# A change to a kernel

A Trainium2 kernel in raw Bass. Each change is traced through the code before it is run; then its result is given, and at the end why.

## The inputs

From the reference program:

~~~python
kernel_name = 'mk_sandwich_d1_jaxref_r2_826f98'
_drawn_inputs = setup_inputs
def setup_inputs(seed: int=0):
    np.random.seed(seed)
    _w = jnp.asarray
    def _L0_attn_setup():
        import math
        import jax, jax.numpy as jnp
        import numpy as np
        N_HEAD = 16
        STEP_DIM = 4
        def _make_mask(T):
            m = jnp.tril(jnp.ones((T, T), dtype=jnp.float32))
            cols = jnp.arange(T)
            keep_col = cols % STEP_DIM != STEP_DIM - 1
            return m * keep_col[None, :].astype(jnp.float32)
        key = jax.random.key(seed)
        ks = jax.random.split(key, 9)
        B, T, C = (2, 1024, 512)
        s = 1.0 / math.sqrt(C)
        return {'x': jax.random.normal(ks[0], (B, T, C), dtype=jnp.float32), 'Wq': jax.random.normal(ks[1], (C, C), dtype=jnp.float32) * s, 'bq': jnp.zeros((C,), dtype=jnp.float32), 'Wk': jax.random.normal(ks[2], (C, C), dtype=jnp.float32) * s, 'bk': jnp.zeros((C,), dtype=jnp.float32), 'Wv': jax.random.normal(ks[3], (C, C), dtype=jnp.float32) * s, 'bv': jnp.zeros((C,), dtype=jnp.float32), 'Wp': jax.random.normal(ks[4], (C, C), dtype=jnp.float32) * s, 'bp': jnp.zeros((C,), dtype=jnp.float32)}
    _L0_attn_in = _L0_attn_setup()
    def _L0_ffn_setup():
        import jax, jax.numpy as jnp
        import numpy as np
        NUM_OPS, B, T, D = (8, 8, 256, 512)
        key = jax.random.key(seed)
        k1, k2, k3, k4 = jax.random.split(key, 4)
        x = jax.random.normal(k1, (B, T, D), dtype=jnp.float32)
        W = jax.random.normal(k2, (NUM_OPS, D, D), dtype=jnp.float32) * 0.02
        b = jnp.zeros((NUM_OPS, D), dtype=jnp.float32)
        logits = 0.001 * jax.random.normal(k3, (NUM_OPS,), dtype=jnp.float32)
        u = jax.random.uniform(k4, (NUM_OPS,), dtype=jnp.float32, minval=1e-06, maxval=1.0 - 1e-06)
        return {'x': x, 'W': W, 'b': b, 'logits': logits, 'u': u}
    _L0_ffn_in = _L0_ffn_setup()
    _d = {'L0_attn_x': _L0_attn_in['x'], 'L0_attn_Wq': _L0_attn_in['Wq'], 'L0_attn_bq': _L0_attn_in['bq'], 'L0_attn_Wk': _L0_attn_in['Wk'], 'L0_attn_bk': _L0_attn_in['bk'], 'L0_attn_Wv': _L0_attn_in['Wv'], 'L0_attn_bv': _L0_attn_in['bv'], 'L0_attn_Wp': _L0_attn_in['Wp'], 'L0_attn_bp': _L0_attn_in['bp'], 'L0_ffn_W': _L0_ffn_in['W'], 'L0_ffn_b': _L0_ffn_in['b'], 'L0_ffn_logits': _L0_ffn_in['logits'], 'L0_ffn_u': _L0_ffn_in['u']}
    _x0 = _d['L0_attn_x']
    _d['L0_attn_x'] = jax.random.normal(jax.random.fold_in(jax.random.key(seed), 1), (4, 2048, 512), dtype=_x0.dtype)
    del _x0
    return _d
def setup_inputs(seed=0):
    import zlib
    import numpy as np
    out = dict(_drawn_inputs(seed))
    spreads = {'L0_attn_bq': (0.0, 0.1),
     'L0_attn_bk': (0.0, 0.1),
     'L0_attn_bv': (0.0, 0.1),
     'L0_attn_bp': (0.0, 0.1),
     'L0_ffn_b': (0.0, 0.1)}
    factors = {}
    for name, (base, spread) in spreads.items():
        noise = np.random.default_rng([zlib.crc32(name.encode()), seed]).standard_normal(out[name].shape)
        drawn = base * np.exp(spread * noise) if base else spread * noise
        out[name] = jnp.asarray(drawn.astype(out[name].dtype))
    for name, factor in factors.items():
        out[name] = (out[name] * factor).astype(out[name].dtype)
    return out
~~~

## The kernel

This version passes the check below. Parts that the changes do not touch are left out, as marked.

~~~python
import concourse.bass as bass
from concourse import mybir
from contextlib import ExitStack
def on_pe(j, sb):
    return sb >= 3 * j or sb % 3 == 1
def chunks(w):
    out, at = [], 0
    while w - at > 512:
        n = min(512, w - at - 96)
        out.append((at, n))
        at += n
    out.append((at, w - at))
    return out
def added(j):
    return [s for s in range(1, 3 * j) if not on_pe(j, s)]
def sum_blocks(j):
    return [s for s in range(j > 0, 3 * j + 1) if on_pe(j, s)] + (["acc"] if j else []) + [3 * j + 1, 3 * j + 2]
def p_blocks(NB, NJ):
    buf, first, before, held = {}, {}, {}, {}
    last, acc = 2, 0
    for u in range(NB * NJ):
        for g in range(4):
# ... lines 23 to 32 left out
class Order:
    LAG = {"pe": 120, "act": 180, "dve": 120, "gp": 100, "sp": 2600, "hbm": 0}
    BANKS = 6
    MOST = {"psW": 2, "psM": 3, "psS": 4}
    TURNS = {"open": 1, "SC2": 1, "QKH": 2, "XP": 2, "XTF": 2, "MHL": 2, "MROW": 2,
             "XR": 3, "SC": 1}
    def __init__(self, NB, NJ):
        self.NJ, self.NU = NJ, NB * NJ
        self.P_WAS = p_blocks(NB, NJ)[2]
        self.steps, self.bank, self.emptier = {}, {}, {}
        self.startup()
        for u in range(self.NU):
            self.front(u)
            self.attend(u)
            self.finish(u)
        self.pe, self.act, self.dve, self.gp, self.sp, self.hbm = ([] for _ in range(6))
        self.run()
    def add(self, engine, rank, ns, name, needs=(), takes=()):
        self.steps[engine, *name] = (rank, ns, needs, takes)
    def startup(self):
        add = self.add
        add("dve", -100, 1200, ("consts",))
        add("act", -100, 2600, ("load_w",))
        for i, n in enumerate((1, 0, 2, 3)):
            add("hbm", -100 + i, 2700, ("land", n), [("act", "load_w")])
        add("sp", -99, 1400, ("load_g",), [("sp", "load_x", 0, 3)])
        add("sp", -98, 7000, ("load_b",), [("sp", "load_g")])
        add("dve", -99, 200, ("ident",), [("sp", "load_g"), ("dve", "consts")])
        add("act", -98, 5400, ("kconst",), [("dve", "consts")])
        add("sp", -80, 1950, ("kcopy",), [("act", "kconst")])
        add("dve", -86, 400, ("choose", 0), [("sp", "load_g")])
        add("act", -86, 4500, ("choose",), [("dve", "choose", 0)])
        add("dve", -86, 900, ("choose", 1), [("act", "choose")])
        add("sp", -86, 2500, ("load_e",), [("dve", "choose", 1), ("sp", "load_b")])
        add("hbm", 0, 2700, ("land", 4), [("sp", "load_e")])
        for n, at in enumerate((-89, -90, -88, 0.1, 0.15)):
            add("dve", at, 2250, ("wmax", n), [("hbm", "land", n), ("dve", "consts")])
        add("dve", -87, 300, ("bmax",), [("sp", "load_b"), ("dve", "consts")])
        for n, at in enumerate((-87, 0.2)):
            add("gp", at, 1200, ("allmax", n), [("dve", "bmax"), ("dve", "scales", 0)][n:n + 1]
                + [("dve", "wmax", i) for i in ((0, 1, 2), (3, 4))[n]])
            add("dve", at, (3000, 1200)[n], ("scales", n), [("gp", "allmax", n), ("dve", "choose", 1)])
        for n, at in ((1, -60), (0, -59), (2, -58), (3, 0.3), (4, 0.4)):
            add("act", at, 2400 if n < 2 else 2000, ("whigh", n), [("dve", "scales", int(n > 2))])
            add("dve", at, 2400, ("wlow", n), [("act", "whigh", n)])
        add("dve", 0.3, 500, ("fold", 0), [("dve", "ident"), ("sp", "load_b")])
        add("pe", 0.3, 3500, ("fold",), [("dve", "fold", 0), ("hbm", "land", 3)], [("psW", ("dve", "fold", 1))])
        add("dve", 0.3, 600, ("fold", 1), [("pe", "fold"), ("sp", "load_b")])
        add("dve", 0.5, 3200, ("fold", 2), [("dve", "fold", 1), ("dve", "wlow", 3), ("dve", "wlow", 4)])
    def moments(self, k, u, r, rank, after):
        self.add("dve", rank, 1060, ("stats", k, u, r), after)
        self.add("gp", rank, 600, ("rstd", k, u, r), [("dve", "stats", k, u, r), ("dve", "consts")])
    def turn(self, k, u, r, rank, after, before=()):
        add = self.add
        add("dve", rank, 340, ("cast", k, u, r), after, [("XP", ("pe", "turn", k, u, r))])
        add("gp", rank, 1115, ("low", k, u, r), [("dve", "cast", k, u, r)])
        add("pe", rank, 600, ("turn", k, u, r), [("gp", "low", k, u, r), ("dve", "ident"), *before],
            [("psW", ("act", "unturn", k, u, r)), ("open", ("pe", "turn", k, u, r))])
    def project(self, job, rank, n, ns, needs):
        for kt in range(4):
            self.add("pe", rank, 3 * n / 2.4 + (220 if kt == 3 and job[0] in "pf" else 10), ("proj", job, kt),
                     [("pe", "proj", job, kt - 1)] if kt else needs,
                     [] if kt else [("psW", ("act", "evac", job)), ("open", ("pe", "proj", job, 3))])
        self.add("act", rank, ns, ("evac", job), [("pe", "proj", job, 3)],
                 [("SC2", ("gp", "rest", job))] if job[0] in "qk" else [])
    def front(self, u):
        add, NJ, j = self.add, self.NJ, u % self.NJ
        s = 4 * u
        used = [("pe", "proj", job, 3) for job in self.users(u - 1)] if u else []
# ... lines 102 to 108 left out
        turned = [("act", "unturn", 1, u, r) for r in range(4)]
        for mt in range(4):
            for which in "kq":
# ... lines 112 to 118 left out
                self.project(job, at, n, 575 if which == "k" else 890,
                             turned + used + [("dve", "wlow", 0 if which == "q" else 1)])
# ... lines 121 to 128 left out
    def users(u):
        return [(w, u, m) for w in "kq" for m in range(4)] + [("v", u, a) for a in range(3)]
    def attend(self, u):
        add, j = self.add, u % self.NJ
        last = 3 * j + 2
        for g in range(4):
# ... lines 135 to 150 left out
            for sb in range(last + 1):
# ... lines 152 to 154 left out
                for a in range(4):
# ... lines 156 to 159 left out
                    held = [("dve", "wlow", n) for n in range(3)]
# ... lines 161 to 184 left out
    def last_use(self, u, g, sb, a):
        j = u % self.NJ
        if sb in sum_blocks(j):
            return "pe", "sum", u, g, sb
        return ("pe", "sum", u, g, "acc") if sb == 0 else ("gp", "add", u, g, sb, a)
    def finish(self, u):
        add, s = self.add, 4 * u + 4
# ... lines 192 to 224 left out
        turns, through = {t: [] for t in self.TURNS}, {}
        held = [(None, None)] * self.BANKS
        def place(t):
            if sum(kind == t and until not in through for kind, until in held) == self.MOST[t]:
                return None
            empty = [(through.get(until, 0), b) for b, (_, until) in enumerate(held) if until is None or until in through]
            return min(empty)[1] if empty else None
        def can(t):
            if t in self.MOST:
                return place(t) is not None
            return len(turns[t]) < self.TURNS[t] or turns[t][-self.TURNS[t]] in through
# ... lines 236 to 276 left out
    def __init__(self, e):
        self.e, self.seen = e, {}
    def wait_ge(self, sem, value):
        if self.seen.get(sem.name, 0) < value:
            self.e.wait_ge(sem, value)
            self.seen[sem.name] = value
def sandwich_block(nc, x, Wq, bq, Wk, bk, Wv, bv, Wp, bp, Wf, bf, logits, uni, cf, cb, out):
# ... lines 284 to 288 left out
    ALU = mybir.AluOpType
    ACT = mybir.ActivationFunctionType
    AX = mybir.AxisListType
    RMAX = bass.bass_isa.ReduceOp.max
    NB, T, C = x.shape
    H, D = 16, 32
    NJ = T // 512
    NU = NB * NJ
    MW = 176
    T0 = (0, 168, 336)
    EPS = 1e-5
    XS = 256.0
    SM = float(2.0 ** 15)
    ctx = ExitStack()
    with ctx:
        def sb(name, shape, dt):
            return ctx.enter_context(nc.sbuf_tensor(name, shape, dt))
        WH = sb("WH", [128, 5, 4, 512], F16)
        WL = sb("WL", [128, 5, 4, 512], F16)
        KST = sb("KST", [128, H, 384 * NJ], F16)
        QST = sb("QST", [128, H, 512], F16)
        V = sb("V", [128, 3 * (NJ + 1), 512], F32)
        XB = sb("XB", [128, 4, 512], F32)
        XT = sb("XT", [128, 8, 512], F16)
        XTH, XTL = XT[:, 0:4, :], XT[:, 4:8, :]
        XP = sb("XP", [128, 2, 2, 512], F16)
        XF = sb("XF", [128, 2, 8, 128], F16)
        QKH = sb("QKH", [128, 2, 512], F16)
        QKL = sb("QKL", [128, 2, 512], F16)
        SC = sb("SC", [128, 3, 512], F32)
        RS = sb("RS", [128, 16], F32)
        P = sb("P", [128, 3, 4, 512], F32)
        OTH = sb("OTH", [128, 4, 512], F16)
        OTL = sb("OTL", [128, 4, 512], F16)
        YX = sb("YX", [128, 4, 512], F32)
        XR = sb("XR", [128, 3, 512], F32)
        R3 = sb("R3", [128, 2, 512], BF16)
        ONB = sb("ONB", [128, 128], BF16)
        RC = sb("RC", [128, 2], F32)
        IDF = V[:, 13, 0:128]
        IDH = sb("IDH", [128, 128], F16)
        CB = sb("CB", [128, 128 + 96 + 3 * MW], BF16)
        ONES = sb("ONES", [128, 32], F32)
        MP = sb("MP", [128, NJ, 4, 4, 4], F32)
        MX = sb("MX", [128, 2, 4, 4], F32)
        MHL = sb("MHL", [128, 2, 4, 2, 4], F16)
        MROW = sb("MROW", [8, 2, 512], F16)
        STA = sb("STA", [128, 4, 4, 6], F32)
        MV = sb("MV", [128, 4, 4, 2], F32)
        RR = sb("RR", [128, 4, 3, 4], F32)
        NHALF = sb("NHALF", [128, 1], F32)
        BIA = sb("BIA", [128, 3, 4], F32)
        BIS = sb("BIS", [128, 2, 4], F32)
        WM = sb("WM", [128, 8], F32)
        WMA = sb("WMA", [128, 8], F32)
        PW = sb("PW", [128, 8], F32)
        BD = sb("BD", [128, 3], F32)
        SW = sb("SW", [128, 8], F32)
        SS = sb("SS", [128, 3], F32)
        CO = sb("CO", [128, 8], F32)
        EX = sb("EX", [128, 2], F32)
        G8 = XR[0:1, 0, 0:80].rearrange("p (k n) -> p k n", n=8)
        GI = XR[0:1, 1, 0:8].bitcast(U32)
        g8 = lambda k: G8[0:1, k, :]
        IDB = CB[:, 0:128]
        MASKM = CB[:, 128:224]
        MASKT = [CB[:, 224 + MW * i:224 + MW * (i + 1)] for i in range(3)]
        def heads_in(w, a):
            return w.rearrange("p k (m a d) -> p (k m) a d", m=4, a=4)[:, :, a, :]
        def heads_apart(w, n, a):
            return w[:, n, :, :].rearrange("p k (m d a) -> p (k m) d a", m=4, a=4)[:, :, :, a]
        stage = [P[:, 0, :, :], P[:, 1, :, :], P[:, 2, :, :], V[:, 3:7, :], V[:, 7:11, :]]
        BVB = V[:, 13, :].rearrange("p (k n) -> p k n", k=4)
        ROUND = V[0:65, 14, 0:256].bitcast(BF16)
        acc = ctx.enter_context(nc.psum_tensor("acc", [128, 6, 512], F32))
        psO = ctx.enter_context(nc.psum_tensor("psO", [128, 512], F32))
        psU = ctx.enter_context(nc.psum_tensor("psU", [128, 512], F32))
        order = Order(NB, NJ)
        def sem(name):
            return ctx.enter_context(nc.semaphore(name))
        p_w, p_m, p_qk, p_pv, p_u = (sem(n) for n in ("p_w", "p_m", "p_qk", "p_pv", "p_u"))
        a_p, a_k, a_w, a_e, a_o, a_m, a_t, a_q, a_v, a_y = (
            sem(n) for n in ("a_p", "a_k", "a_w", "a_e", "a_o", "a_m", "a_t", "a_q", "a_v", "a_y"))
        v_p, v_c, v_w, v_f, v_ln, v_n, v_q, v_m, v_o = (
            sem(n) for n in ("v_p", "v_c", "v_w", "v_f", "v_ln", "v_n", "v_q", "v_m", "v_o"))
        g_c, g_ln, g_p, g_q, g_s, g_o, g_r = (sem(n) for n in ("g_c", "g_ln", "g_p", "g_q", "g_s", "g_o", "g_r"))
        d_k, d_cf, d_cb, d_lg, d_lu, d_b, d_bp, d_bf = (
            sem(n) for n in ("d_k", "d_cf", "d_cb", "d_lg", "d_lu", "d_b", "d_bp", "d_bf"))
        d_w = [sem(f"d_w{n}") for n in range(5)]
# ... lines 378 to 380 left out
        d_qk = {w: [sem(f"d_{w}{m}") for m in range(4)] for w in "qk"}
        d_m = [sem(f"d_m{g}") for g in range(4)]
        READY, IDH_AT, FOLDED = 7, 8, 19
        BIAS = 9 * 16
        def counted(steps, signals):
            total, value = {}, {}
            for s in steps:
                name, n = signals(s)
                if n:
                    total[name] = total.get(name, 0) + n
                    value[s] = total[name]
            return value
        PE = counted(order.pe, lambda s: {
            "proj": ("w", int(s[0] == "proj" and s[2] == 3)), "turn": ("w", 1), "fold": ("w", 1), "peak": ("m", 1),
            "shift": ("m", 1), "score": ("qk", 1), "pv": ("pv", 1), "sum": ("u", 1)}[s[0]])
        AC = counted(order.act, lambda s: ({"q": ("q", 2), "k": ("q", 1), "v": ("v", 1), "p": ("y", 1),
                                            "f": ("y", 1)}[s[1][0]] if s[0] == "evac" else
                                           {"load_w": (None, 0), "choose": ("p", 4), "kconst": ("k", 1),
# ... lines 399 to 401 left out
        DV = counted(order.dve, lambda s: {
            "choose": ("p", 4 if s[-1] else 2), "consts": ("c", 7), "ident": ("c", 1), "wmax": ("p", 1), "bmax": ("p", 3),
            "scales": ("p", 7 if s[-1] else 19), "wlow": ("w", 4 if s[-1] in (0, 1) else 1),
            "fold": ("f", 17 if s[-1] == 2 else 1), "stats": ("ln", 4), "norm": ("n", 1), "cast": ("n", 1),
            "high": ("q", 1), "peak": ("m", 1), "peaks": ("m", 3), "invert": ("o", 3)}[s[0]])
        GP = counted(order.gp, lambda s: {
            "allmax": ("c", 1), "rstd": ("ln", 1), "low": ("p", 1), "rest": ("q", 1), "add": ("s", 1),
            "scale": ("o", 1), "olow": ("o", 1), "add_x": ("r", 1), "add_y": ("r", 1)}[s[0]])
        staged = max(DV["wlow", n] for n in range(3))
# ... lines 411 to 417 left out
        def bank(*step):
            return acc[:, order.bank[step], :]
        def emptied(engine, *step):
            if engine == "dve":
                return {"peak": v_m, "fold": v_f}[step[0]], DV[step]
            if step[0] == "evac":
                return {"q": a_q, "k": a_q, "v": a_v, "p": a_y, "f": a_y}[step[1][0]], AC[step]
            return {"exp": a_e, "shift": a_m, "unturn": a_t}[step[0]], AC[step]
        def scored(u, g):
            return max(PE["score", u, g, s_, a] for s_ in range(3 * (u % NJ) + 3) for a in range(4))
        def projected(u):
            return max(PE["proj", x, 3] for x in Order.users(u))
        def turned(u):
            return max(AC["unturn", 1, u, r] for r in range(4))
        def valued(u):
            return max(AC["evac", ("v", u, a)] for a in range(3))
        def exped(u, g, sb_):
            return max(AC["exp", u, g, sb_, a] for a in range(4))
        block = ctx.enter_context(nc.Block())
        @block.sync
        def _(e):
            sp = Lean(e)
            def rows(t, u, r):
                b, j = divmod(u, NJ)
                return t[b, 512 * j + 128 * r:512 * j + 128 * r + 128, :]
            for s in order.sp:
# ... lines 444 to 449 left out
                elif kind == "load_g":
                    e.dma_start(g8(0), logits[None, :]).then_inc(d_lg, 16)
                    e.dma_start(g8(1), uni[None, :]).then_inc(d_lu, 16)
                    e.dma_start(IDF, cf).then_inc(d_cf, 16)
                elif kind == "load_b":
                    for n, b in enumerate((bq, bk)):
                        for k in range(4):
                            e.dma_start(BIA[:, n, k:k + 1], b[128 * k:128 * k + 128].rearrange("(a d) -> d a", a=4),
                                        allow_slow_non_contiguous=True).then_inc(d_b, 16)
                    e.dma_start(BIA[:, 2, :], bv.rearrange("(k p) -> p k", p=128),
                                allow_slow_non_contiguous=True).then_inc(d_b, 16)
# ... lines 461 to 510 left out
        def _(e):
            gp = Lean(e)
            for s in order.gp:
                kind = s[0]
                if kind == "allmax":
                    gp.wait_ge(v_p, max([DV["wmax", n] for n in ((0, 1, 2), (3, 4))[s[1]]]
                                        + [DV["scales", 0] if s[1] else DV["bmax",]]))
                    e.partition_all_reduce(WMA[:, :], WM[:, :], 128, RMAX).then_inc(g_c, 1)
                elif kind == "rstd":
# ... lines 520 to 564 left out
        def _(e):
            ac = Lean(e)
            for s in order.act:
                kind = s[0]
                if kind == "load_w":
                    for n, w in ((1, Wk), (0, Wq), (2, Wv)):
                        e.dma_start(stage[n], w.rearrange("(k p) n -> p k n", p=128)).then_inc(d_w[n], 16)
                    e.dma_start(CB[:, :], cb).then_inc(d_cb, 16)
                    e.dma_start(stage[3], Wp.rearrange("(k p) n -> p k n", p=128)).then_inc(d_w[3], 16)
# ... lines 574 to 587 left out
                elif kind == "whigh":
                    n = s[1]
                    ac.wait_ge(v_p, DV["scales", int(n > 2)] - (14 if n < 3 else 0))
                    if n < 2:
                        for a in range(4):
                            e.activation(heads_apart(WH, n, a), heads_in(stage[n], a), ACT.Copy,
# ... lines 594 to 687 left out
        def _(e):
            dv = Lean(e)
            def pow2(o, i):
                return e.tensor_scalar(o.bitcast(I32), i.bitcast(I32), 0x7F800000, None, ALU.bitwise_and, ALU.bypass)
            for s in order.dve:
                kind = s[0]
                if kind == "consts":
                    e.memset(ONES[:, :], 1.0).then_inc(v_c, 1)
                    e.memset(NHALF[:, :], -0.5).then_inc(v_c, 1)
                    e.memset(WM[:, :], 0.0).then_inc(v_c, 1)
# ... lines 698 to 794 left out
                elif kind == "wmax":
# ... lines 796 to 798 left out
                    e.tensor_reduce(WM[:, n:n + 1], stage[n].rearrange("p k n -> p (k n)"), AX.X, ALU.max,
                                    apply_absolute_value=True).then_inc(v_p, 1)
                elif kind == "bmax":
                    dv.wait_ge(v_c, READY)
                    dv.wait_ge(d_b, BIAS)
                    for n in range(3):
                        e.tensor_reduce(WM[:, 5 + n:6 + n], BIA[:, n, :], AX.X, ALU.max,
                                        apply_absolute_value=True).then_inc(v_p, 1)
                elif kind == "scales":
                    c = (slice(0, 3), slice(3, 5))[s[1]]
                    at = DV[s] - (7 if s[1] else 19)
                    dv.wait_ge(g_c, s[1] + 1)
                    e.tensor_scalar(WMA[:, :], WMA[:, :], 1e-18, None, ALU.max, ALU.bypass).then_inc(v_p, 1)
                    dv.wait_ge(v_p, at + 1)
                    pow2(PW[:, c], WMA[:, c]).then_inc(v_p, 1)
# ... lines 814 to 818 left out
                    dv.wait_ge(v_p, at + 5)
                    if s[1]:
                        e.tensor_scalar(CO[:, 4:5], CO[:, 4:5], 1.0 / XS, None, ALU.mult, ALU.bypass).then_inc(v_p, 1)
                        dv.wait_ge(v_p, at + 6)
                        e.tensor_tensor(CO[:, 3:4], CO[:, 3:4], CO[:, 5:6], ALU.mult).then_inc(v_p, 1)
                        continue
                    e.scalar_tensor_tensor(out=BD[:, :], in0=WMA[:, 0:3], scalar=float(C), in1=WMA[:, 5:8], op0=ALU.mult,
                                           op1=ALU.add).then_inc(v_p, 1)
                    dv.wait_ge(v_p, at + 6)
                    pow2(BD[:, :], BD[:, :]).then_inc(v_p, 1)
                    dv.wait_ge(v_p, at + 7)
                    e.reciprocal(SS[:, :], BD[:, :]).then_inc(v_p, 1)
                    dv.wait_ge(v_p, at + 8)
                    e.tensor_scalar(SS[:, 0:2], SS[:, 0:2], 2.0 ** 11, None, ALU.mult, ALU.bypass).then_inc(v_p, 1)
                    e.tensor_scalar(SS[:, 2:3], SS[:, 2:3], 2.0 ** 14, None, ALU.mult, ALU.bypass).then_inc(v_p, 1)
                    dv.wait_ge(v_p, at + 10)
                    e.tensor_scalar(CO[:, 5:8], CO[:, 0:3], 1.0 / XS, None, ALU.mult, ALU.bypass).then_inc(v_p, 1)
                    dv.wait_ge(v_p, at + 11)
                    e.tensor_tensor(CO[:, 0:2], CO[:, 5:7], SS[:, 0:2], ALU.mult).then_inc(v_p, 1)
                    e.tensor_scalar(CO[:, 2:3], CO[:, 7:8], 1.0, None, ALU.mult, ALU.bypass).then_inc(v_p, 1)
                    dv.wait_ge(v_p, at + 13)
                    e.reciprocal(CO[:, 5:6], SS[:, 2:3]).then_inc(v_p, 1)
# ... lines 841 to 843 left out
                    dv.wait_ge(v_p, at + 17)
                    e.reciprocal(EX[:, 1:2], EX[:, 0:1]).then_inc(v_p, 1)
                    dv.wait_ge(v_p, at + 18)
                    e.tensor_scalar(EX[:, 1:2], EX[:, 1:2], float(D) ** -0.5, None, ALU.mult, ALU.bypass).then_inc(v_p, 1)
                elif kind == "wlow":
                    n = s[1]
                    if n < 2:
                        for a in range(4):
                            dv.wait_ge(a_w, AC["whigh", n] - 3 + a)
                            e.scalar_tensor_tensor(out=heads_apart(WL, n, a), in0=heads_in(stage[n], a), scalar=SW[:, n:n + 1],
                                                   in1=heads_apart(WH, n, a), op0=ALU.mult, op1=ALU.subtract).then_inc(v_w, 1)
# ... lines 855 to 868 left out
                    e.tensor_tensor(V[:, 11, :], V[:, 11, :], bank("fold"), ALU.add).then_inc(v_f, 1)
# ... lines 870 to 891 left out
        def _(e):
            pe = Lean(e)
            for s in order.pe:
# ... lines 895 to 908 left out
                elif kind == "proj":
# ... lines 910 to 925 left out
                    if kt == 0:
                        if name in "qkv":
                            pe.wait_ge(v_w, DV["wlow", "qkv".index(name)])
# ... lines 929 to 944 left out
                elif kind == "fold":
# ... lines 946 to 1017 left out
_INS = ['L0_attn_x', 'L0_attn_Wq', 'L0_attn_bq', 'L0_attn_Wk', 'L0_attn_bk', 'L0_attn_Wv', 'L0_attn_bv',
        'L0_attn_Wp', 'L0_attn_bp', 'L0_ffn_W', 'L0_ffn_b', 'L0_ffn_logits', 'L0_ffn_u']
def kernel(**inputs):
# ... lines 1021 to 1027 left out
    def give(name, a):
        arrays[f"in_{name}_dram"] = a
        args.append(nc.dram_tensor(f"in_{name}_dram", a.shape, _mybir.dt.from_np(a.dtype), kind="ExternalInput").ap())
    for name in _INS:
        give(name, _np.ascontiguousarray(inputs[name]))
    BIG = -1.0e38
    cb = _np.zeros((128, 128 + 96 + 3 * 176), _np.float32)
# ... lines 1035 to 1044 left out
    args.append(nc.dram_tensor("out_0_dram", shape, _mybir.dt.float32, kind="ExternalOutput").ap())
# ... lines 1046 to 1049 left out
~~~

## The check

Each version is built for the chip and then run in the instruction-level simulator with its race detector on. The run must end, and the outputs must be finite and agree with the reference within bounds. A version can fail by a data race, a semaphore race, a deadlock, NaN or inf, wrong values, a read of memory that it has not written, or a refusal by the build. The simulator fills memory that was never written with NaN and refuses most reads of bytes that still belong to an earlier tile.

## Change 1, to the kernel above

~~~diff
--- before.py
+++ after.py
@@ -52,33 +52,39 @@
     def startup(self):
         add = self.add
         add("dve", -100, 1200, ("consts",))
-        add("act", -100, 2600, ("load_w",))
+        add("act", -100, 7500, ("load_b",))
+        add("sp", -99, 3200, ("load_w",), [("sp", "load_x", 0, 3)])
         for i, n in enumerate((1, 0, 2, 3)):
-            add("hbm", -100 + i, 2700, ("land", n), [("act", "load_w")])
-        add("sp", -99, 1400, ("load_g",), [("sp", "load_x", 0, 3)])
-        add("sp", -98, 7000, ("load_b",), [("sp", "load_g")])
-        add("dve", -99, 200, ("ident",), [("sp", "load_g"), ("dve", "consts")])
-        add("act", -98, 5400, ("kconst",), [("dve", "consts")])
-        add("sp", -80, 1950, ("kcopy",), [("act", "kconst")])
-        add("dve", -86, 400, ("choose", 0), [("sp", "load_g")])
+            add("hbm", -100 + i, (3500, 2700, 2700, 2900)[i], ("land", n), [("sp", "load_x", 0, 3)])
+        add("hbm", -101, 2500, ("land", "b"), [("act", "load_b")])
+        add("dve", -97, 200, ("ident",), [("act", "load_b"), ("dve", "consts")])
+        add("act", -99, 5400, ("kconst",), [("dve", "consts")])
+        add("sp", 0.5, 1950, ("kcopy",), [("act", "kconst")])
+        add("dve", -86, 400, ("choose", 0), [("act", "load_b")])
         add("act", -86, 4500, ("choose",), [("dve", "choose", 0)])
         add("dve", -86, 900, ("choose", 1), [("act", "choose")])
-        add("sp", -86, 2500, ("load_e",), [("dve", "choose", 1), ("sp", "load_b")])
+        add("sp", -86, 2500, ("load_e",), [("dve", "choose", 1), ("sp", "load_w")])
         add("hbm", 0, 2700, ("land", 4), [("sp", "load_e")])
-        for n, at in enumerate((-89, -90, -88, 0.1, 0.15)):
+        for n, at in enumerate((-89, -90, -40, -39, 0.1)):
             add("dve", at, 2250, ("wmax", n), [("hbm", "land", n), ("dve", "consts")])
-        add("dve", -87, 300, ("bmax",), [("sp", "load_b"), ("dve", "consts")])
-        for n, at in enumerate((-87, 0.2)):
-            add("gp", at, 1200, ("allmax", n), [("dve", "bmax"), ("dve", "scales", 0)][n:n + 1]
-                + [("dve", "wmax", i) for i in ((0, 1, 2), (3, 4))[n]])
-            add("dve", at, (3000, 1200)[n], ("scales", n), [("gp", "allmax", n), ("dve", "choose", 1)])
-        for n, at in ((1, -60), (0, -59), (2, -58), (3, 0.3), (4, 0.4)):
-            add("act", at, 2400 if n < 2 else 2000, ("whigh", n), [("dve", "scales", int(n > 2))])
+        add("dve", -88, 200, ("bmax",), [("hbm", "land", "b"), ("dve", "consts")])
+        for n, at in enumerate((-87, -38, 0.2)):
+            add("pe", at, 300, ("allmax", n), [("dve", "ident"), ("dve", "bmax")] + [("dve", "scales", n - 1)] * (n > 0)
+                + [("dve", "wmax", i) for i in ((0, 1), (2, 3), (4,))[n]], [("psW", ("dve", "allmax", n))])
+            add("dve", at, 500, ("allmax", n), [("pe", "allmax", n)])
+            add("pe", at, 300, ("allspread", n), [("dve", "allmax", n)], [("psW", ("dve", "scales", n))])
+            add("dve", at, (2700, 2000, 1100)[n], ("scales", n), [("pe", "allspread", n)])
+        for n, at in ((1, -60), (0, -55)):
+            for m in range(4):
+                add("act", at + m, 1170, ("whigh", n, m), [("dve", "scales", 0)])
+                add("dve", at + m, 1140, ("wlow", n, m), [("act", "whigh", n, m)])
+        for n, at in ((2, -36), (3, 0.3), (4, 0.4)):
+            add("act", at, 2000, ("whigh", n), [("dve", "scales", 2 if n == 4 else 1)])
             add("dve", at, 2400, ("wlow", n), [("act", "whigh", n)])
-        add("dve", 0.3, 500, ("fold", 0), [("dve", "ident"), ("sp", "load_b")])
+        add("dve", 0.3, 500, ("fold", 0), [("dve", "ident"), ("hbm", "land", "b")])
         add("pe", 0.3, 3500, ("fold",), [("dve", "fold", 0), ("hbm", "land", 3)], [("psW", ("dve", "fold", 1))])
-        add("dve", 0.3, 600, ("fold", 1), [("pe", "fold"), ("sp", "load_b")])
-        add("dve", 0.5, 3200, ("fold", 2), [("dve", "fold", 1), ("dve", "wlow", 3), ("dve", "wlow", 4)])
+        add("dve", 0.3, 600, ("fold", 1), [("pe", "fold"), ("hbm", "land", "b")])
+        add("dve", 0.5, 3200, ("fold", 2), [("dve", "fold", 1), ("dve", "wlow", 3), ("dve", "wlow", 4), ("dve", "scales", 2)])
     def moments(self, k, u, r, rank, after):
         self.add("dve", rank, 1060, ("stats", k, u, r), after)
         self.add("gp", rank, 600, ("rstd", k, u, r), [("dve", "stats", k, u, r), ("dve", "consts")])
@@ -117,7 +123,7 @@
                 old = u - 1 if which == "q" or j == 0 else u - 1 - j
                 used = [("pe", "score", old, mt, 3 * (old % NJ) + 2, a) for a in range(4) if old >= 0]
                 self.project(job, at, n, 575 if which == "k" else 890,
-                             turned + used + [("dve", "wlow", 0 if which == "q" else 1)])
+                             turned + used + [("dve", "wlow", 0 if which == "q" else 1, mt)])
                 add("dve", at, 270 if which == "k" else 340, ("high", job), [("act", "evac", job)], [("QKH", ("sp", "spread", job))])
                 add("gp", at, 870 if which == "k" else 1110, ("rest", job), [("dve", "high", job)])
                 add("sp", at, 1950, ("spread", job), [("gp", "rest", job)])
@@ -157,7 +163,7 @@
                         [("sp", "shift", u, g), ("sp", "kcopy")],
                         [("psS", ("act", "exp", u, g, sb, a))])
                     was = self.P_WAS.get((u, g, sb))
-                    held = [("dve", "wlow", n) for n in range(3)]
+                    held = [("dve", "wlow", n, 3) for n in range(2)] + [("dve", "wlow", 2)]
                     if was:
                         held = [("pe", "pv", *was), self.last_use(*was, a)]
                     add("act", at, 0.98 * w + 70, ("exp", u, g, sb, a), [("pe", "score", u, g, sb, a)] + held)
@@ -325,7 +331,8 @@
         R3 = sb("R3", [128, 2, 512], BF16)
         ONB = sb("ONB", [128, 128], BF16)
         RC = sb("RC", [128, 2], F32)
-        IDF = V[:, 13, 0:128]
+        IDF = V[:, 14, 256:384]
+        ON8 = V[0:8, 14, 384:512]
         IDH = sb("IDH", [128, 128], F16)
         CB = sb("CB", [128, 128 + 96 + 3 * MW], BF16)
         ONES = sb("ONES", [128, 32], F32)
@@ -341,6 +348,8 @@
         BIS = sb("BIS", [128, 2, 4], F32)
         WM = sb("WM", [128, 8], F32)
         WMA = sb("WMA", [128, 8], F32)
+        WX = sb("WX", [8, 1], F32)
+        WD = sb("WD", [8, 8], F32)
         PW = sb("PW", [128, 8], F32)
         BD = sb("BD", [128, 3], F32)
         SW = sb("SW", [128, 8], F32)
@@ -353,10 +362,6 @@
         IDB = CB[:, 0:128]
         MASKM = CB[:, 128:224]
         MASKT = [CB[:, 224 + MW * i:224 + MW * (i + 1)] for i in range(3)]
-        def heads_in(w, a):
-            return w.rearrange("p k (m a d) -> p (k m) a d", m=4, a=4)[:, :, a, :]
-        def heads_apart(w, n, a):
-            return w[:, n, :, :].rearrange("p k (m d a) -> p (k m) d a", m=4, a=4)[:, :, :, a]
         stage = [P[:, 0, :, :], P[:, 1, :, :], P[:, 2, :, :], V[:, 3:7, :], V[:, 7:11, :]]
         BVB = V[:, 13, :].rearrange("p (k n) -> p k n", k=4)
         ROUND = V[0:65, 14, 0:256].bitcast(BF16)
@@ -366,12 +371,12 @@
         order = Order(NB, NJ)
         def sem(name):
             return ctx.enter_context(nc.semaphore(name))
-        p_w, p_m, p_qk, p_pv, p_u = (sem(n) for n in ("p_w", "p_m", "p_qk", "p_pv", "p_u"))
+        p_x, p_w, p_m, p_qk, p_pv, p_u = (sem(n) for n in ("p_x", "p_w", "p_m", "p_qk", "p_pv", "p_u"))
         a_p, a_k, a_w, a_e, a_o, a_m, a_t, a_q, a_v, a_y = (
             sem(n) for n in ("a_p", "a_k", "a_w", "a_e", "a_o", "a_m", "a_t", "a_q", "a_v", "a_y"))
         v_p, v_c, v_w, v_f, v_ln, v_n, v_q, v_m, v_o = (
             sem(n) for n in ("v_p", "v_c", "v_w", "v_f", "v_ln", "v_n", "v_q", "v_m", "v_o"))
-        g_c, g_ln, g_p, g_q, g_s, g_o, g_r = (sem(n) for n in ("g_c", "g_ln", "g_p", "g_q", "g_s", "g_o", "g_r"))
+        g_ln, g_p, g_q, g_s, g_o, g_r = (sem(n) for n in ("g_ln", "g_p", "g_q", "g_s", "g_o", "g_r"))
         d_k, d_cf, d_cb, d_lg, d_lu, d_b, d_bp, d_bf = (
             sem(n) for n in ("d_k", "d_cf", "d_cb", "d_lg", "d_lu", "d_b", "d_bp", "d_bf"))
         d_w = [sem(f"d_w{n}") for n in range(5)]
@@ -380,7 +385,7 @@
         d_o = [sem(f"d_o{i}") for i in range(3)]
         d_qk = {w: [sem(f"d_{w}{m}") for m in range(4)] for w in "qk"}
         d_m = [sem(f"d_m{g}") for g in range(4)]
-        READY, IDH_AT, FOLDED = 7, 8, 19
+        READY, IDH_AT, FOLDED = 8, 9, 19
         BIAS = 9 * 16
         def counted(steps, signals):
             total, value = {}, {}
@@ -391,23 +396,23 @@
                     value[s] = total[name]
             return value
         PE = counted(order.pe, lambda s: {
-            "proj": ("w", int(s[0] == "proj" and s[2] == 3)), "turn": ("w", 1), "fold": ("w", 1), "peak": ("m", 1),
+            "proj": ("w", int(s[0] == "proj" and s[2] == 3)), "turn": ("w", 1), "fold": ("w", 1), "allmax": ("x", 1), "allspread": ("x", 1), "peak": ("m", 1),
             "shift": ("m", 1), "score": ("qk", 1), "pv": ("pv", 1), "sum": ("u", 1)}[s[0]])
         AC = counted(order.act, lambda s: ({"q": ("q", 2), "k": ("q", 1), "v": ("v", 1), "p": ("y", 1),
                                             "f": ("y", 1)}[s[1][0]] if s[0] == "evac" else
-                                           {"load_w": (None, 0), "choose": ("p", 4), "kconst": ("k", 1),
+                                           {"load_b": (None, 0), "choose": ("p", 4), "kconst": ("k", 1),
                                             "whigh": ("w", 4 if s[0] == "whigh" and s[1] < 2 else 1), "exp": ("e", 1),
                                             "out": ("o", 1), "ohigh": ("o", 1), "shift": ("m", 1),
                                             "unturn": ("t", 2 if s[0] == "unturn" and s[1] == 1 else 1)}[s[0]]))
         DV = counted(order.dve, lambda s: {
-            "choose": ("p", 4 if s[-1] else 2), "consts": ("c", 7), "ident": ("c", 1), "wmax": ("p", 1), "bmax": ("p", 3),
-            "scales": ("p", 7 if s[-1] else 19), "wlow": ("w", 4 if s[-1] in (0, 1) else 1),
+            "choose": ("p", 4 if s[-1] else 2), "consts": ("c", 8), "ident": ("c", 1), "wmax": ("p", 1), "bmax": ("p", 3),
+            "allmax": ("p", 2), "scales": ("p", (16, 12, 6)[s[-1]] if s[0] == "scales" else 0), "wlow": ("w", 4 if s[0] == "wlow" and s[1] < 2 else 1),
             "fold": ("f", 17 if s[-1] == 2 else 1), "stats": ("ln", 4), "norm": ("n", 1), "cast": ("n", 1),
             "high": ("q", 1), "peak": ("m", 1), "peaks": ("m", 3), "invert": ("o", 3)}[s[0]])
         GP = counted(order.gp, lambda s: {
-            "allmax": ("c", 1), "rstd": ("ln", 1), "low": ("p", 1), "rest": ("q", 1), "add": ("s", 1),
+            "rstd": ("ln", 1), "low": ("p", 1), "rest": ("q", 1), "add": ("s", 1),
             "scale": ("o", 1), "olow": ("o", 1), "add_x": ("r", 1), "add_y": ("r", 1)}[s[0]])
-        staged = max(DV["wlow", n] for n in range(3))
+        staged = max(DV[s] for s in (("wlow", 0, 3), ("wlow", 1, 3), ("wlow", 2)))
         q_job = [s[1] for s in order.dve if s[0] == "high"]
         q_slot = {s: n for n, s in enumerate(q_job)}
         t_job = [s[1:] for s in order.dve if s[0] == "cast"]
@@ -419,7 +424,7 @@
             return acc[:, order.bank[step], :]
         def emptied(engine, *step):
             if engine == "dve":
-                return {"peak": v_m, "fold": v_f}[step[0]], DV[step]
+                return {"peak": v_m, "fold": v_f, "allmax": v_p, "scales": v_p}[step[0]], DV[step]
             if step[0] == "evac":
                 return {"q": a_q, "k": a_q, "v": a_v, "p": a_y, "f": a_y}[step[1][0]], AC[step]
             return {"exp": a_e, "shift": a_m, "unturn": a_t}[step[0]], AC[step]
@@ -447,17 +452,11 @@
                     if u:
                         sp.wait_ge(g_p, GP["low", 1, u - 1, r])
                     e.dma_start(XB[:, r, :], rows(x, u, r)).then_inc(d_x[r], 16)
-                elif kind == "load_g":
-                    e.dma_start(g8(0), logits[None, :]).then_inc(d_lg, 16)
-                    e.dma_start(g8(1), uni[None, :]).then_inc(d_lu, 16)
-                    e.dma_start(IDF, cf).then_inc(d_cf, 16)
-                elif kind == "load_b":
-                    for n, b in enumerate((bq, bk)):
-                        for k in range(4):
-                            e.dma_start(BIA[:, n, k:k + 1], b[128 * k:128 * k + 128].rearrange("(a d) -> d a", a=4),
-                                        allow_slow_non_contiguous=True).then_inc(d_b, 16)
-                    e.dma_start(BIA[:, 2, :], bv.rearrange("(k p) -> p k", p=128),
-                                allow_slow_non_contiguous=True).then_inc(d_b, 16)
+                elif kind == "load_w":
+                    for n, w in ((1, Wk), (0, Wq), (2, Wv)):
+                        e.dma_start(stage[n], w.rearrange("(k p) n -> p k n", p=128)).then_inc(d_w[n], 16)
+                    e.dma_start(CB[:, :], cb).then_inc(d_cb, 16)
+                    e.dma_start(stage[3], Wp.rearrange("(k p) n -> p k n", p=128)).then_inc(d_w[3], 16)
                     e.dma_start(V[:, 11, :], bp[None, :].broadcast_to([128, 512])).then_inc(d_bp, 16)
                 elif kind == "load_e":
                     sp.wait_ge(v_p, DV["choose", 1])
@@ -512,11 +511,7 @@
             gp = Lean(e)
             for s in order.gp:
                 kind = s[0]
-                if kind == "allmax":
-                    gp.wait_ge(v_p, max([DV["wmax", n] for n in ((0, 1, 2), (3, 4))[s[1]]]
-                                        + [DV["scales", 0] if s[1] else DV["bmax",]]))
-                    e.partition_all_reduce(WMA[:, :], WM[:, :], 128, RMAX).then_inc(g_c, 1)
-                elif kind == "rstd":
+                if kind == "rstd":
                     k, u, r = s[1:]
                     gp.wait_ge(v_c, READY)
                     gp.wait_ge(v_ln, DV["stats", k, u, r])
@@ -566,11 +561,16 @@
             ac = Lean(e)
             for s in order.act:
                 kind = s[0]
-                if kind == "load_w":
-                    for n, w in ((1, Wk), (0, Wq), (2, Wv)):
-                        e.dma_start(stage[n], w.rearrange("(k p) n -> p k n", p=128)).then_inc(d_w[n], 16)
-                    e.dma_start(CB[:, :], cb).then_inc(d_cb, 16)
-                    e.dma_start(stage[3], Wp.rearrange("(k p) n -> p k n", p=128)).then_inc(d_w[3], 16)
+                if kind == "load_b":
+                    e.dma_start(g8(0), logits[None, :]).then_inc(d_lg, 16)
+                    e.dma_start(g8(1), uni[None, :]).then_inc(d_lu, 16)
+                    e.dma_start(IDF, cf).then_inc(d_cf, 16)
+                    for n, b in enumerate((bq, bk)):
+                        for k in range(4):
+                            e.dma_start(BIA[:, n, k:k + 1], b[128 * k:128 * k + 128].rearrange("(a d) -> d a", a=4),
+                                        allow_slow_non_contiguous=True).then_inc(d_b, 16)
+                    e.dma_start(BIA[:, 2, :], bv.rearrange("(k p) -> p k", p=128),
+                                allow_slow_non_contiguous=True).then_inc(d_b, 16)
                 elif kind == "choose":
                     ac.wait_ge(d_lu, 16)
                     e.activation(g8(2), g8(1), ACT.Ln).then_inc(a_p, 1)
@@ -587,10 +587,12 @@
                                  ACT.Copy, scale=SM).then_inc(a_k, 1)
                 elif kind == "whigh":
                     n = s[1]
-                    ac.wait_ge(v_p, DV["scales", int(n > 2)] - (14 if n < 3 else 0))
+                    ac.wait_ge(v_p, DV["scales", max(n - 1, 0) // 2 + (n > 1) - (n > 2)] - (11, 11, 7, 7, 1)[n])
                     if n < 2:
-                        for a in range(4):
-                            e.activation(heads_apart(WH, n, a), heads_in(stage[n], a), ACT.Copy,
+                        c = slice(128 * s[2], 128 * s[2] + 128)
+                        for k in range(4):
+                            e.activation(WH[:, n, k, c].rearrange("p (d a) -> p a d", a=4),
+                                         stage[n][:, k, c].rearrange("p (a d) -> p a d", a=4), ACT.Copy,
                                          scale=SW[:, n:n + 1]).then_inc(a_w, 1)
                     else:
                         e.activation(WH[:, n, :, :].rearrange("p k n -> p (k n)"), stage[n].rearrange("p k n -> p (k n)"),
@@ -694,6 +696,7 @@
                 if kind == "consts":
                     e.memset(ONES[:, :], 1.0).then_inc(v_c, 1)
                     e.memset(NHALF[:, :], -0.5).then_inc(v_c, 1)
+                    e.memset(ON8, 1.0).then_inc(v_c, 1)
                     e.memset(WM[:, :], 0.0).then_inc(v_c, 1)
                     e.memset(MP[:, :, :, :, :], -3.0e38).then_inc(v_c, 1)
                     e.memset(ONB[:, :], 1.0).then_inc(v_c, 1)
@@ -804,11 +807,18 @@
                     for n in range(3):
                         e.tensor_reduce(WM[:, 5 + n:6 + n], BIA[:, n, :], AX.X, ALU.max,
                                         apply_absolute_value=True).then_inc(v_p, 1)
+                elif kind == "allmax":
+                    at = DV[s] - 2
+                    dv.wait_ge(p_x, PE[s])
+                    e.tensor_reduce(WX[:, :], bank(*s)[0:8, 0:128], AX.X, ALU.max).then_inc(v_p, 1)
+                    dv.wait_ge(v_p, at + 1)
+                    dv.wait_ge(d_cf, 16)
+                    e.tensor_scalar(WD[:, :], IDF[0:8, 0:8], WX[:, 0:1], None, ALU.mult, ALU.bypass).then_inc(v_p, 1)
                 elif kind == "scales":
-                    c = (slice(0, 3), slice(3, 5))[s[1]]
-                    at = DV[s] - (7 if s[1] else 19)
-                    dv.wait_ge(g_c, s[1] + 1)
-                    e.tensor_scalar(WMA[:, :], WMA[:, :], 1e-18, None, ALU.max, ALU.bypass).then_inc(v_p, 1)
+                    c = (slice(0, 2), slice(2, 4), slice(4, 5))[s[1]]
+                    at = DV[s] - (16, 12, 6)[s[1]]
+                    dv.wait_ge(p_x, PE["allspread", s[1]])
+                    e.tensor_scalar(WMA[:, :], bank("allspread", s[1])[:, 0:8], 1e-18, None, ALU.max, ALU.bypass).then_inc(v_p, 1)
                     dv.wait_ge(v_p, at + 1)
                     pow2(PW[:, c], WMA[:, c]).then_inc(v_p, 1)
                     dv.wait_ge(v_p, at + 2)
@@ -816,42 +826,54 @@
                     dv.wait_ge(v_p, at + 3)
                     e.tensor_scalar(SW[:, c], SW[:, c], 2.0 ** 14, None, ALU.mult, ALU.bypass).then_inc(v_p, 1)
                     e.tensor_scalar(CO[:, c], PW[:, c], 2.0 ** -14, None, ALU.mult, ALU.bypass).then_inc(v_p, 1)
-                    dv.wait_ge(v_p, at + 5)
-                    if s[1]:
-                        e.tensor_scalar(CO[:, 4:5], CO[:, 4:5], 1.0 / XS, None, ALU.mult, ALU.bypass).then_inc(v_p, 1)
+                    if s[1] == 2:
+                        dv.wait_ge(v_p, at + 5)
+                        e.tensor_scalar(CO[:, c], CO[:, c], 1.0 / XS, None, ALU.mult, ALU.bypass).then_inc(v_p, 1)
+                        continue
+                    if s[1] == 1:
+                        e.scalar_tensor_tensor(out=BD[:, 2:3], in0=WMA[:, 2:3], scalar=float(C), in1=WMA[:, 7:8],
+                                               op0=ALU.mult, op1=ALU.add).then_inc(v_p, 1)
                         dv.wait_ge(v_p, at + 6)
+                        pow2(BD[:, 2:3], BD[:, 2:3]).then_inc(v_p, 1)
+                        dv.wait_ge(v_p, at + 7)
+                        e.reciprocal(SS[:, 2:3], BD[:, 2:3]).then_inc(v_p, 1)
+                        dv.wait_ge(v_p, at + 8)
+                        e.tensor_scalar(SS[:, 2:3], SS[:, 2:3], 2.0 ** 14, None, ALU.mult, ALU.bypass).then_inc(v_p, 1)
+                        e.tensor_scalar(CO[:, 2:3], CO[:, 2:3], 1.0 / XS, None, ALU.mult, ALU.bypass).then_inc(v_p, 1)
+                        dv.wait_ge(v_p, at + 9)
+                        e.reciprocal(CO[:, 5:6], SS[:, 2:3]).then_inc(v_p, 1)
+                        dv.wait_ge(v_p, at + 11)
                         e.tensor_tensor(CO[:, 3:4], CO[:, 3:4], CO[:, 5:6], ALU.mult).then_inc(v_p, 1)
                         continue
-                    e.scalar_tensor_tensor(out=BD[:, :], in0=WMA[:, 0:3], scalar=float(C), in1=WMA[:, 5:8], op0=ALU.mult,
+                    e.scalar_tensor_tensor(out=BD[:, c], in0=WMA[:, c], scalar=float(C), in1=WMA[:, 5:7], op0=ALU.mult,
                                            op1=ALU.add).then_inc(v_p, 1)
                     dv.wait_ge(v_p, at + 6)
-                    pow2(BD[:, :], BD[:, :]).then_inc(v_p, 1)
+                    pow2(BD[:, c], BD[:, c]).then_inc(v_p, 1)
                     dv.wait_ge(v_p, at + 7)
-                    e.reciprocal(SS[:, :], BD[:, :]).then_inc(v_p, 1)
+                    e.reciprocal(SS[:, c], BD[:, c]).then_inc(v_p, 1)
                     dv.wait_ge(v_p, at + 8)
-                    e.tensor_scalar(SS[:, 0:2], SS[:, 0:2], 2.0 ** 11, None, ALU.mult, ALU.bypass).then_inc(v_p, 1)
-                    e.tensor_scalar(SS[:, 2:3], SS[:, 2:3], 2.0 ** 14, None, ALU.mult, ALU.bypass).then_inc(v_p, 1)
+                    e.tensor_scalar(SS[:, c], SS[:, c], 2.0 ** 11, None, ALU.mult, ALU.bypass).then_inc(v_p, 1)
+                    e.tensor_scalar(CO[:, c], CO[:, c], 1.0 / XS, None, ALU.mult, ALU.bypass).then_inc(v_p, 1)
                     dv.wait_ge(v_p, at + 10)
-                    e.tensor_scalar(CO[:, 5:8], CO[:, 0:3], 1.0 / XS, None, ALU.mult, ALU.bypass).then_inc(v_p, 1)
-                    dv.wait_ge(v_p, at + 11)
-                    e.tensor_tensor(CO[:, 0:2], CO[:, 5:7], SS[:, 0:2], ALU.mult).then_inc(v_p, 1)
-                    e.tensor_scalar(CO[:, 2:3], CO[:, 7:8], 1.0, None, ALU.mult, ALU.bypass).then_inc(v_p, 1)
-                    dv.wait_ge(v_p, at + 13)
-                    e.reciprocal(CO[:, 5:6], SS[:, 2:3]).then_inc(v_p, 1)
+                    e.tensor_tensor(CO[:, c], CO[:, c], SS[:, c], ALU.mult).then_inc(v_p, 1)
                     for n in range(2):
                         e.tensor_scalar(BIS[:, n, :], BIA[:, n, :], SS[:, n:n + 1], None, ALU.mult, ALU.bypass).then_inc(v_p, 1)
                     e.tensor_tensor(EX[:, 0:1], SS[:, 0:1], SS[:, 1:2], ALU.mult).then_inc(v_p, 1)
-                    dv.wait_ge(v_p, at + 17)
+                    dv.wait_ge(v_p, at + 14)
                     e.reciprocal(EX[:, 1:2], EX[:, 0:1]).then_inc(v_p, 1)
-                    dv.wait_ge(v_p, at + 18)
+                    dv.wait_ge(v_p, at + 15)
                     e.tensor_scalar(EX[:, 1:2], EX[:, 1:2], float(D) ** -0.5, None, ALU.mult, ALU.bypass).then_inc(v_p, 1)
                 elif kind == "wlow":
                     n = s[1]
                     if n < 2:
-                        for a in range(4):
-                            dv.wait_ge(a_w, AC["whigh", n] - 3 + a)
-                            e.scalar_tensor_tensor(out=heads_apart(WL, n, a), in0=heads_in(stage[n], a), scalar=SW[:, n:n + 1],
-                                                   in1=heads_apart(WH, n, a), op0=ALU.mult, op1=ALU.subtract).then_inc(v_w, 1)
+                        c = slice(128 * s[2], 128 * s[2] + 128)
+                        for k in range(4):
+                            dv.wait_ge(a_w, AC["whigh", n, s[2]] - 3 + k)
+                            e.scalar_tensor_tensor(out=WL[:, n, k, c].rearrange("p (d a) -> p a d", a=4),
+                                                   in0=stage[n][:, k, c].rearrange("p (a d) -> p a d", a=4),
+                                                   scalar=SW[:, n:n + 1],
+                                                   in1=WH[:, n, k, c].rearrange("p (d a) -> p a d", a=4),
+                                                   op0=ALU.mult, op1=ALU.subtract).then_inc(v_w, 1)
                     else:
                         dv.wait_ge(a_w, AC["whigh", n])
                         e.scalar_tensor_tensor(out=WL[:, n, :, :].rearrange("p k n -> p (k n)"),
@@ -925,7 +947,7 @@
                         ops = xf[:, kt, :], xf[:, 4 + kt, :], WH[:, 4, kt, :], WL[:, 4, kt, :]
                     if kt == 0:
                         if name in "qkv":
-                            pe.wait_ge(v_w, DV["wlow", "qkv".index(name)])
+                            pe.wait_ge(v_w, DV["wlow", 2] if name == "v" else DV["wlow", "qk".index(name), i])
                             pe.wait_ge(a_t, turned(u))
                         elif name == "p":
                             pe.wait_ge(g_o, max(GP["olow", u, g] for g in range(4)))
@@ -942,6 +964,13 @@
                         i = e.matmul(o, ONB[0:65, :], R3[0:65, bias, :], start=False, stop=True)
                     if kt == 3:
                         i.then_inc(p_w, 1)
+                elif kind == "allmax":
+                    pe.wait_ge(v_c, IDH_AT)
+                    pe.wait_ge(v_p, max([DV["wmax", n] for n in ((0, 1), (2, 3), (4,))[s[1]]] + [DV["bmax",]]))
+                    e.matmul(bank(*s)[0:8, 0:128], WM[:, :], IDF, start=True, stop=True).then_inc(p_x, 1)
+                elif kind == "allspread":
+                    pe.wait_ge(v_p, DV["allmax", s[1]])
+                    e.matmul(bank(*s)[:, 0:8], ON8, WD[:, :], start=True, stop=True).then_inc(p_x, 1)
                 elif kind == "fold":
                     pe.wait_ge(v_f, 1)
                     pe.wait_ge(d_w[3], 16)
~~~

### Trace

**1. The diff, hunk by hunk.**
- startup: `load_b` moves to ACT and `load_w` to SP. The GpSimd `allmax` becomes PE `allmax`, DVE `allmax` and PE `allspread`, for three groups (weights 0,1; 2,3; 4). `whigh`/`wlow` of weights 0 and 1 split by m.
- front/attend: needs renamed to `("wlow", n, mt)` and `("wlow", n, 3)`.
- Buffers: `IDF` moves to V slot 14, columns 256:384. New `ON8`, `WX` [8,1], `WD` [8,8]. `heads_in`/`heads_apart` go.
- Semaphores: `p_x` in, `g_c` out. READY 8, IDH_AT 9. The count tables change.
- `emptied`: entries for `allmax` and `scales` on `v_p`.
- SP, GpSimd, ACT: moved DMAs, the all-reduce removed, the `whigh` wait rewritten.
- DVE: one more memset, `allmax`, `scales` rewritten in three variants, `wlow` per m.
- PE: the proj wait, and the two new matmuls.

**2. V slot 14.** T = 2048 gives NJ = 4, so V has 15 slots and index 14 exists. `ROUND` takes floats 0:256, `IDF` 256:384 and `ON8` 384:512, which are disjoint. `BVB` is slot 13, so the old overlap of `IDF` with `BVB` is gone. That matters because `allmax` 2 at rank 0.2 still reads `IDF`. The staging slots are 3 to 10 and `bp` is in 11. No printed line puts anything else in these columns.

**3. consts and READY.** One memset is added: 7 + 1 = 8 = READY, and ident gives 9 = IDH_AT. PE `allmax` waits `v_c` for IDH_AT, which covers the `WM` and `ON8` memsets and, through ident, the identity load. Closed.

**4. The counts of `scales`.**
- Variant 0: max 1, pow2 2, reciprocal 3, SW 4, CO 5, BD 6, pow2 7, reciprocal 8, SS 9, CO/XS 10, CO*SS 11, BIS 12 and 13, EX 14, reciprocal 15, scale 16. The total of 16 agrees, and the waits at +14 and +15 name the EX writes.
- Variant 1: 1 to 5 alike, BD 6, pow2 7, reciprocal 8, SS 9, CO2 10, reciprocal CO5 11, product 12. Agrees; the wait at +11 covers CO5 and CO3.
- Variant 2: 5 + 1 = 6. Agrees.

In every variant the SW column is increment 4.

**5. The `whigh` wait.** The line is `ac.wait_ge(v_p, DV["scales", max(n - 1, 0) // 2 + (n > 1) - (n > 2)] - (11, 11, 7, 7, 1)[n])`. Does the index reach the right group for each n?
- n=0: 0 + 0 - 0 = 0. Target 16 - 11 = 5, past SW at 4.
- n=1: 0//2 = 0. Same.
- n=2: 1//2 = 0, + 1 - 0 = 1. Target 12 - 7 = 5. Right.
- n=3: 2//2 = 1, + 1 - 1 = 1. Right.
- n=4: 3//2 = 1, + 1 - 1 = 1. The group of weight 4 is `slice(4, 5)`, which is `scales` 2.

So `whigh` 4 waits only for increment 11 of `scales` 1. The order table needs `("dve", "scales", 2 if n == 4 else 1)`, but that only places the step in ACT's list and emits no wait. The subtrahend 1 (6 - 1 = 5) would fit `scales` 2, so the index is off by one.

**6. What `whigh` 4 then reads.** It is an activation over `stage[4]` = `V[:, 7:11, :]` on ACT, with a per-partition scale, by the pattern of the n < 2 branch `SW[:, n:n + 1]`. `SW[:, 4:5]` is written by DVE at increment 4 of `scales` 2. `stage[4]` is filled by the DMA of `load_e`; its landing is observed by `wmax` 4 on DVE, which precedes `scales` 2. Neither is implied by `scales` 1: by the needs, `scales` 1 depends on `wmax` 2 and 3 only, and `allmax` 2 needs `scales` 1 first. ACT's `Lean` helper would issue nothing for n=4 after n=3 anyway: the target of n=4 is increment 11, and unless an intervening wait adds something, nothing else is fetched. The old line named `scales` 1 when that group held columns 3:5, so it covered weight 4 then.

**7. Could another ACT wait cover it?** The printed part of the `whigh` branch holds only that `v_p` wait. One such chain would be ACT, earlier in its list, waiting on a PE result that itself waited on DVE work after `scales` 2, for instance the next user of the `allspread` 2 bank. The schedule is built in left-out lines, so such a chain cannot be excluded. ACT may reach `whigh` 4 with `evac` or `exp` steps before it, whose own waits may be on older work. Nothing printed provides the order deliberately.

**8. WM under PE `allmax`.** `e.matmul(bank(*s)[0:8, 0:128], WM[:, :], IDF, ...)` reads all eight columns, while group 0 waits only for `wmax` 0, 1 and `bmax`. May DVE write column 2 meanwhile? `wmax` 2 has rank -40 and needs only its landing and consts. The DVE step `allmax` 0, which waits `p_x`, comes first only if it is ready: PE costs about 300 ns plus 120 ns lag each way, and land 2 follows land 0 by 2700 ns against a `wmax` of 2250 ns. The margin is near 450 to 540 ns, so the order depends on the left-out `run` and on other DVE work. If `wmax` 2 precedes `allmax` 0 in DVE's list, the write is unordered with the PE read, unless one of the left-out lines of `wmax` waits. A second possible race of the same kind, open.

**9. The new operands.** `WM` [128,8] stationary and `IDF` [128,128] moving give [8,128], within a bank. `ON8` [8,128] and `WD` [8,8] give [128,8]. DVE reads each PSUM result as its only PSUM input, which the PSUM page allows. `WD` = identity times `WX` is diagonal, so the ones-matmul spreads each maximum to all partitions. Rewriting `WD` in group 1 follows `scales` 0, which waited for `allspread` 0. Legal and ordered.

**10. The removed GpSimd block and the split weights.** Its wait for `wmax`/`bmax` reappears in PE `allmax`, except that group 2 relies on DVE order for `scales` 1. `whigh` (n,m) emits four increments and `wlow` waits `AC[...] - 3 + k`, which are 1 to 4 of that step. The slices 128m write WH columns in (d a) order, as before. proj waits `DV["wlow", "qk".index(name), i]`: q gives 0 and k gives 1, matching. `staged` takes both m=3 steps and `("wlow", 2)`. Closed.

**11. Weighing.** The firmest finding is step 5: ACT reads `SW[:, 4:5]` and `stage[4]` with no printed ordering after DVE's `scales` 2 or the `load_e` DMA. The write and the read are on different engines, so a race detector would report it unless a chance chain orders them. Step 8 is a second possible race, met earlier if it occurs. Should the read outrun the write it would instead find unwritten SW, but the unordered pair is the primary fault. The forecast is a data race, with the remaining doubt on an accidental chain.

Verdict before the run: it fails with a data race (chance of passing: 17 in 100).

### Result

The version failed with a data race.

~~~text
RaceCondition: Single-core race (core 0)
READ(WM) without proper synchronization with prior op WRITE(WM) which is DVE instruction #45, but this READ is only synchronized with DVE instructions through #44.
Prior Instruction I-11312 : DVE TensorReduce wait:S[d_w2]>=16 out=[dt.float32@WM_set+2:[[8, 128], [1, 1]]] in=[dt.float32@P_set+4096:[[6144, 128], [1, 2048]]] op=AluOpType.max axis=AxisListType.X apply_absolute_value=True  update:S[v_p]++1
Current Instruction I-19542 :  PE Matmult wait:S[v_p]>=7 out=[dt.float32@acc_set+2048:[[3072, 8], [1, 128]]] in=[dt.float32@V_set+7424:[[7680, 128], [1, 128]], dt.float32@WM_set:[[8, 128], [1, 8]]] start_tensor_calc=True stop_tensor_calc=True tile_size=(128, 32) tile_position=(0, 0)  update:S[p_x]++1
~~~

## Trying a fix

Step 8 found this: PE `allmax` 0 reads all of `WM` after `v_p` >= 7 (`wmax` 0 and 1, `bmax` 3, `choose` 0 2), while DVE #45, `wmax` 2, writes column 2. `wmax` 4 also writes a column that `allmax` 1 reads. Each group needs its own copy; step 5's index is mended too.

~~~diff
--- before.py
+++ after.py
@@ -347,5 +347,5 @@
         BIA = sb("BIA", [128, 3, 4], F32)
         BIS = sb("BIS", [128, 2, 4], F32)
-        WM = sb("WM", [128, 8], F32)
+        WM = sb("WM", [128, 3, 8], F32)
         WMA = sb("WMA", [128, 8], F32)
         WX = sb("WX", [8, 1], F32)
@@ -588,5 +588,5 @@
                 elif kind == "whigh":
                     n = s[1]
-                    ac.wait_ge(v_p, DV["scales", max(n - 1, 0) // 2 + (n > 1) - (n > 2)] - (11, 11, 7, 7, 1)[n])
+                    ac.wait_ge(v_p, DV["scales", (0, 0, 1, 1, 2)[n]] - (11, 11, 7, 7, 1)[n])
                     if n < 2:
                         c = slice(128 * s[2], 128 * s[2] + 128)
@@ -698,5 +698,5 @@
                     e.memset(NHALF[:, :], -0.5).then_inc(v_c, 1)
                     e.memset(ON8, 1.0).then_inc(v_c, 1)
-                    e.memset(WM[:, :], 0.0).then_inc(v_c, 1)
+                    e.memset(WM[:, :, :], 0.0).then_inc(v_c, 1)
                     e.memset(MP[:, :, :, :, :], -3.0e38).then_inc(v_c, 1)
                     e.memset(ONB[:, :], 1.0).then_inc(v_c, 1)
@@ -800,5 +800,5 @@
                     dv.wait_ge(v_c, READY)
                     dv.wait_ge(d_w[n], 16)
-                    e.tensor_reduce(WM[:, n:n + 1], stage[n].rearrange("p k n -> p (k n)"), AX.X, ALU.max,
+                    e.tensor_reduce(WM[:, n // 2, n:n + 1], stage[n].rearrange("p k n -> p (k n)"), AX.X, ALU.max,
                                     apply_absolute_value=True).then_inc(v_p, 1)
                 elif kind == "bmax":
@@ -806,5 +806,5 @@
                     dv.wait_ge(d_b, BIAS)
                     for n in range(3):
-                        e.tensor_reduce(WM[:, 5 + n:6 + n], BIA[:, n, :], AX.X, ALU.max,
+                        e.tensor_reduce(WM[:, n // 2, 5 + n:6 + n], BIA[:, n, :], AX.X, ALU.max,
                                         apply_absolute_value=True).then_inc(v_p, 1)
                 elif kind == "allmax":
@@ -968,5 +968,5 @@
                     pe.wait_ge(v_c, IDH_AT)
                     pe.wait_ge(v_p, max([DV["wmax", n] for n in ((0, 1), (2, 3), (4,))[s[1]]] + [DV["bmax",]]))
-                    e.matmul(bank(*s)[0:8, 0:128], WM[:, :], IDF, start=True, stop=True).then_inc(p_x, 1)
+                    e.matmul(bank(*s)[0:8, 0:128], WM[:, s[1], :], IDF, start=True, stop=True).then_inc(p_x, 1)
                 elif kind == "allspread":
                     pe.wait_ge(v_p, DV["allmax", s[1]])
~~~

Groups 0, 1 and 2 read disjoint blocks whose writers their waits name, and the biases fall beside the weights that `scales` pairs them with. No count and no order entry changes. `whigh` 4 now waits for increment 5 of `scales` 2, past its `SW` write. `WM` grows by 64 bytes per partition, and SBUF is nearly full. The larger doubt is a left-out wait that still assumes two `scales` groups. Chance of passing: 72 in 100.

The patched version passed the check.

The race that stopped the run is gone, and the patch cures it without an added wait: each group's matmul reads a block of `WM` that later groups' `wmax` steps never write. It takes 64 more bytes per partition. A copy for each group is one cure and not the only one: a wait for `wmax` 2 before PE `allmax` 0, as the kernel had before the change, would also order the reported pair. The new `whigh` index was in the same run, so no run shows by itself that it was needed. The patched version was not run on a chip.

## Why change 1 failed

The rule comes from the message: a read must be ordered with every write to its bytes, and a wait on an engine's count does not order that engine's writes past that count. DVE ran `wmax` 2 before its own `allmax` 0, whose `p_x` wait would have put the write after the read.

Before the change the GpSimd `allmax` 0 also read all of `WM`, but it waited for `wmax` 2 too.

By the code a chip would take no harm from this pair (not run). Column 2 reaches only row 2 of the product and then `WMA` column 2, which group 0 never uses. Its value is zero or the maximum, both finite, and group 1 reads it again after waiting.

The trace in hindsight. Step 8 found the real cause but left it open, and step 11 ranked step 5's fault above it. Step 8's own numbers favoured the race: land 2 comes 450 ns after `wmax` 0 ends, the PE round trip takes 540 ns. The rest of that timing rested on the left-out `run`; the message settles it.

Step 5's fault is real in the code: `whigh` 4 waits on `scales` 1. It was not reported, so its effect is not run; the patched version cures it with `(0, 0, 1, 1, 2)[n]`.

Step 6 is false where it says `Lean` "would issue nothing for n=4 after n=3 anyway": the targets are increments 5 and 11 of `scales` 1, so a wait is due unless another step has already waited that far. Its "depends on `wmax` 2 and 3 only" is too narrow as well: by the needs `allmax` 1 also follows `ident`, `bmax` and `scales` 0, though none of these brings in `wmax` 4.

Step 10 excepts only "group 2"; group 1 has no explicit `scales` 0 wait either.

Step 3 rested on left-out `ident` lines.

To carry over. When one reduction over a shared statistics tile is split into groups that start earlier, compare the columns each read spans with the writers its wait names. A full-width read races with any later group's writer that nothing orders against it, even if that column is unused.
